# A change to a kernel

A Trainium2 kernel in raw Bass for eight cores. Each change is traced through the code before it is run; then its result is given, and at the end why.

## The inputs

From the reference program:

~~~python
kernel_name = 'mk_recurrent_d1_jaxref_1024_9d6f33'
def setup_inputs(seed: int = 0):
    np.random.seed(seed)
    _w = jnp.asarray
    def _L0_attn_setup():
        import jax, jax.numpy as jnp
        import numpy as np
        D_MODEL = 1024
        N_HEADS = 16
        D_K = D_MODEL // N_HEADS
        THETA = 10000.0
        EPS = 1e-08
        def _apply_rope(t):
            s = t.shape[-2]
            pos = jnp.arange(s, dtype=jnp.float32)
            kidx = jnp.arange(D_K // 2, dtype=jnp.float32)
            ang = pos[:, None] / THETA ** (2.0 * kidx / D_K)
            cos, sin = (jnp.cos(ang), jnp.sin(ang))
            x1 = t[..., 0::2]
            x2 = t[..., 1::2]
            r1 = cos * x1 - sin * x2
            r2 = sin * x1 + cos * x2
            return jnp.stack([r1, r2], axis=-1).reshape(t.shape)
        def _my_softmax(x, axis):
            m = jnp.max(x, axis=axis, keepdims=True)
            e = jnp.exp(x - m)
            return e / (jnp.sum(e, axis=axis, keepdims=True) + EPS)
        key = jax.random.key(seed)
        ks = jax.random.split(key, 9)
        B, S = (4, 2048)
        x = jax.random.normal(ks[0], (B, S, D_MODEL), dtype=jnp.float32)
        scale = 0.02
        Wq = jax.random.normal(ks[1], (D_MODEL, D_MODEL), dtype=jnp.float32) * scale
        Wk = jax.random.normal(ks[2], (D_MODEL, D_MODEL), dtype=jnp.float32) * scale
        Wv = jax.random.normal(ks[3], (D_MODEL, D_MODEL), dtype=jnp.float32) * scale
        Wo = jax.random.normal(ks[4], (D_MODEL, D_MODEL), dtype=jnp.float32) * scale
        bq = jax.random.normal(ks[5], (D_MODEL,), dtype=jnp.float32) * scale
        bk = jax.random.normal(ks[6], (D_MODEL,), dtype=jnp.float32) * scale
        bv = jax.random.normal(ks[7], (D_MODEL,), dtype=jnp.float32) * scale
        bo = jax.random.normal(ks[8], (D_MODEL,), dtype=jnp.float32) * scale
        return {'x': x, 'Wq': Wq, 'bq': bq, 'Wk': Wk, 'bk': bk, 'Wv': Wv, 'bv': bv, 'Wo': Wo, 'bo': bo}
    _L0_attn_in = _L0_attn_setup()
    def _L0_ffn_setup():
        import jax, jax.numpy as jnp
        import numpy as np
        DIM = 1024
        HIDDEN = 3072
        SCALE = 1.0 / 127.0
        def _dequant(w_int, dtype):
            return w_int.astype(dtype) * jnp.asarray(SCALE, dtype)
        key = jax.random.key(seed)
        k_x, k_g, k_u, k_d = jax.random.split(key, 4)
        x = jax.random.normal(k_x, (4, 2048, DIM), dtype=jnp.float32)
        w_gate = jax.random.randint(k_g, (HIDDEN, DIM), -127, 128, dtype=jnp.int32)
        w_up = jax.random.randint(k_u, (HIDDEN, DIM), -127, 128, dtype=jnp.int32)
        w_down = jax.random.randint(k_d, (DIM, HIDDEN), -127, 128, dtype=jnp.int32)
        return {'x': x, 'w_gate': w_gate, 'w_up': w_up, 'w_down': w_down}
    _L0_ffn_in = _L0_ffn_setup()
    _d = {
        "L0_attn_x": _L0_attn_in["x"],
        "L0_attn_Wq": _L0_attn_in["Wq"],
        "L0_attn_bq": _L0_attn_in["bq"],
        "L0_attn_Wk": _L0_attn_in["Wk"],
        "L0_attn_bk": _L0_attn_in["bk"],
        "L0_attn_Wv": _L0_attn_in["Wv"],
        "L0_attn_bv": _L0_attn_in["bv"],
        "L0_attn_Wo": _L0_attn_in["Wo"],
        "L0_attn_bo": _L0_attn_in["bo"],
        "L0_ffn_w_gate": _L0_ffn_in["w_gate"],
        "L0_ffn_w_up": _L0_ffn_in["w_up"],
        "L0_ffn_w_down": _L0_ffn_in["w_down"],
    }
    _x0 = _d["L0_attn_x"]
    _d["L0_attn_x"] = jax.random.normal(jax.random.fold_in(jax.random.key(seed), 1), (8, 4096, 1024), dtype=_x0.dtype)
    del _x0
    return _d
~~~

## The kernel

This version passes the check below. Parts that the changes do not touch are left out, as marked.

~~~python
import contextlib
import numpy as np
import ml_dtypes
import concourse.bass as bass
import concourse.mybir as mybir
from concourse.bass_utils import run_bass_kernel_spmd
F32 = mybir.dt.float32
BF16 = mybir.dt.bfloat16
I32 = mybir.dt.int32
AF = mybir.ActivationFunctionType
ALU = mybir.AluOpType
D = 1024
NH = 16
DK = 64
NG = 8
HID = 3072
NHC = HID // 128
NDC = D // 128
NWT = 2 * NHC + 3 * NDC
SWAP = [(i + 16) % 32 for i in range(32)]
def key_tiles(it, i):
    if i < 4 * it:
        return [(i, 512, 0, 0)]
    return {0: [(4 * it, 512, 0, 0)],
            1: [(4 * it + 1, 384, 128, 0), (4 * it + 3, 128, 384, 384)],
            2: [(4 * it + 2, 256, 256, 0)]}[i - 4 * it]
def context_blocks(it):
    return [[i, i + 1] for i in range(0, 4 * it, 2)] + [[4 * it, 4 * it + 1, 4 * it + 2]]
VSLOT = (0, 1, 2, 3, 0, 1, 3, 2)
NROPED = 4
CROSS = 230
class Plan:
    def __init__(self, nIT):
# ... lines 34 to 39 left out
        for s, (g, it, i) in enumerate(self.steps):
            if i == 0:
                self.first[g, it] = s
        self.pieces, self.block_steps, self.freed, self.group_end, self.half_last = [], [], {}, {}, set()
        halves = nblock = 0
        for G, (g, it) in enumerate(self.order):
            blocks = context_blocks(it)
            b = self.first[g, it]
            for n, block in enumerate(blocks):
                for k in range(2):
                    for i in block:
                        self.pieces.append((b + i, k ^ (nblock & 1), halves, n == 0 and k == 0 and i == 0,
                                            n == len(blocks) - 1, i == block[0], k == 0 and i == block[0]))
                        self.block_steps.append((b + block[0], b + block[-1]))
                    self.half_last.add(len(self.pieces) - 1)
                    halves += 1
                for i in block:
                    self.freed[b + i] = halves
                nblock += 1
            self.group_end[G] = halves
# ... lines 60 to 62 left out
    def last_step(self, g, it):
        return self.first[g, it] + 4 * it + 2
    def _order(self, nIT):
# ... lines 66 to 78 left out
        for kind, g, tt, _ in f[self.npre:]:
            if g == 0:
                due[kind, g, tt, 0], early[kind, g, tt, 0] = 6 if kind == "P" else 8, -1
            elif kind == "V":
                used = [g_old for g_old in range(2 * g) for v in (2 * g, 2 * g + 1) if VSLOT[g_old] == VSLOT[v]]
                early[kind, g, tt, 0] = max([self.last_step(g_old, nIT - 1) + 7 for g_old in used] + [-1])
                begin, end = max(early[kind, g, tt, 0], self.first[2 * g - 2, 0]), self.first[2 * g, 0] - 8
                due[kind, g, tt, 0] = begin + (tt + 1) * (end - begin) // nIT - 20
            else:
                due[kind, g, tt, 0] = self.first[g, tt] - 40
                G = self.pos[g, tt]
                early[kind, g, tt, 0] = max([self.last_step(g - 2, nIT - 1) + 2 if g > 1 else -1]
                                            + [self.last_step(*self.order[G - 8]) + 2 if G >= 8 else -1])
        f[self.npre:] = sorted(f[self.npre:], key=lambda a: due[a])
        self.fill = f
        self.due, self.early = [due[a] for a in f[self.npre:]], [early[a] for a in f[self.npre:]]
        run = 1 << 30
        for k in reversed(range(len(self.due))):
            run = min(run, self.due[k])
            self.due[k] = run
        self.at = {k: n for n, k in enumerate(f)}
    def _columns(self, s):
        return sum(w for _, w, _, _ in key_tiles(self.steps[s][1], self.steps[s][2]))
    def _rehearse(self):
        n = self.n
        unit, to_act, to_pe, evict_f, evict_c = 216, 290, 120, 2200, 2500
        exp_done, ended, self.items = {}, {}, {}
        self.fill_done, self.evict_at, self.ends_at = {}, {}, {}
        pe = act = f_free = c_free = credit = 0.0
        pi = fi = units = 0
        left = len(self.due) * 16
        s = -1
        while s + 1 < n or pi < len(self.pieces) or fi < len(self.due):
            if s + 1 < n:
                cols = self._columns(s + 1)
                pe = max(pe, exp_done[s - 1] + to_pe if s >= 1 else 0) + unit * cols / 512
                begin = max(act, pe + to_act, ended[self.freed[s - 9] - 1] + 170 + to_act if s >= 9 else 0)
                act = begin + (921 if cols == 512 else 510)
                exp_done[s + 1] = begin + (1024 if cols == 512 else 600)
            limit = exp_done[s] + to_pe if 0 <= s and s + 2 < n else (1e12 if s >= 0 else 400)
            rate = max([((k + 1 - fi) * 16 - units) / max(self.due[k] - s - 2 * (k - fi), 3)
                        for k in range(fi, len(self.due))] + [0.0])
            credit = min(credit + rate, 8.0)
            slot = self.items.setdefault(s, [])
            while pi < len(self.pieces) or fi < len(self.due):
                late = f_ok = c_at = None
                if pi < len(self.pieces):
                    p, way, half, first, last, begins, _ = self.pieces[pi]
                    oldest, newest = self.block_steps[pi]
                    late = oldest <= s - 8
                    if newest <= s:
                        c_at = exp_done[newest] + to_pe + (1000 if last else 0)
                        if first and half:
                            c_at = max(c_at, c_free)
                        if begins and half and way != self.pieces[pi - 1][1]:
                            c_at = max(c_at, ended[half - 1] + CROSS)
                if not late and pe + unit / 2 >= limit + (unit if fi < len(self.due) and self.due[fi] <= s else 0):
                    break
                f_at = max(f_free, pe) if fi < len(self.due) and self.early[fi] <= s else None
                if late or (c_at is not None and c_at <= pe and s - oldest >= 7):
                    pick = "c"
                elif f_at is not None and f_at <= pe and credit >= 1:
                    pick = "f"
                elif c_at is not None and c_at <= pe:
                    pick = "c"
                elif f_at is not None and f_at <= pe and (credit > -8 or s + 2 >= n):
                    pick = "f"
                else:
                    wake = min([a for a in (c_at, f_at if credit > -8 else None) if a is not None] + [1e13])
                    if wake >= limit:
                        break
                    pe = max(pe + 1, wake)
                    continue
                slot.append(pick)
                if pick == "c":
                    pe = max(pe, c_at) + unit * self._columns(p) / 512
                    if pi in self.half_last:
                        ended[half] = pe
                        if half + 1 in self.group_end.values():
                            G = [G for G, e in self.group_end.items() if e == half + 1][0]
                            self.ends_at.setdefault(s, []).append(G)
                            c_free = pe + evict_c
                    pi += 1
                else:
# ... lines 163 to 165 left out
                    if units == 16:
                        nth = self.npre + fi
                        self.fill_done.setdefault(s, []).append(nth)
                        slow = pe + to_act > exp_done[s] - 500 if s >= 0 else True
                        self.evict_at.setdefault(s + 1 if slow else s, []).append(nth)
                        f_free = pe + evict_f
                        fi, units = fi + 1, 0
            s += 1
        assert fi == len(self.due) and pi == len(self.pieces), (fi, pi)
        self.last_slot = s
        self.length = act
    def _vector_jobs(self):
        cost = {"Q": [700, 420, 420, 530], "N": [710, 710, 360, 815, 860, 690]}
        cost["K"] = cost["Q"]
        arrive = []
        evicted = {n: s for s, l in self.evict_at.items() for n in l}
        ends = {G: s for s, l in self.ends_at.items() for G in l}
        for n, s in evicted.items():
            kind, g, tt, _ = self.fill[n]
            if kind == "P":
                nxt = [evicted[k] - 1 for k in range(n + 1, len(self.fill)) if self.fill[k][0] == "P"]
                end = min(nxt[:1] + [self.first[g, tt] - 3])
                arrive += [(s, end, n, "Q"), (s, end, n, "K")]
        for tt in range(NROPED, self.nIT - 1):
            n, end = self.at["P", 0, tt, 0], self.first[0, tt] - 4
            arrive += [(end - 20, end, n, "Q"), (end - 20, end, n, "K")]
        for G, s in ends.items():
            arrive.append((s + 1, ends.get(G + 1, 1 << 30) - 1, G, "N"))
        arrive.sort(key=lambda a: (a[0], a[1], a[2], a[3] != "Q"))
        self.jobs, self.jobs_ops, self.norm_slot = [], {}, {}
        fixed = {}
        for n, s in evicted.items():
            fixed[s] = fixed.get(s, 0) + 1500
        for s in ends.values():
            fixed[s] = fixed.get(s, 0) + 1400
        for s, (g, it, i) in enumerate(self.steps):
            if i >= 4 * it:
                fixed[s] = fixed.get(s, 0) + 300
        self.rope_at = {}
        for tt in range(NROPED):
            self.rope_at["Q", 0, tt], self.rope_at["K", 0, tt] = 2 * tt, 2 * tt + 1
        now, op, credit, waiting = None, 0, 0.0, []
        for s in range(-1, self.last_slot + 14):
            credit = min(max(credit + 920 - fixed.get(s, 0), 100), 600)
            while arrive and arrive[0][0] <= s:
                waiting.append(arrive.pop(0))
            while now or waiting:
                urgent = any(a[1] <= s for a in waiting + ([now] if now else []))
                if credit <= 0 and not urgent:
                    break
                if not now:
                    now = min(waiting, key=lambda a: (a[1], a[2], a[3] != "Q"))
                    waiting.remove(now)
                    self.jobs.append((now[3], now[2]))
                    if now[3] != "N":
                        _, g, tt, _ = self.fill[now[2]]
                        self.rope_at[now[3], g, tt] = len(self.rope_at)
                credit -= cost[now[3]][op]
                self.jobs_ops[s] = self.jobs_ops.get(s, 0) + 1
                op += 1
                if op == len(cost[now[3]]):
                    if now[3] == "N":
                        self.norm_slot[now[2]] = s
                    now, op = None, 0
        assert not (arrive or waiting or now)
        self.store_at = {}
        for G, s in self.norm_slot.items():
            self.store_at.setdefault(s + 1, []).append(G)
def build_program(S):
    nIT = S // 512
    nRT = S // 128
    nJT = S // 128
    plan = Plan(nIT)
    NSTEP = plan.n
    NGRP = NG * nIT
    NFILL = len(plan.fill)
    NROPE = len(plan.rope_at)
    NPRE = plan.npre
    SLOTS = range(-1, plan.last_slot + 15)
    nc = bass.Bass("TRN2", target_bir_lowering=False)
    xin = nc.dram_tensor("x", [S, D], F32, kind="ExternalInput").ap()
    wq_l = nc.dram_tensor("wq_l", [NG, 128, D], F32, kind="ExternalInput").ap()
    wk_l = nc.dram_tensor("wk_l", [NG, 128, D], F32, kind="ExternalInput").ap()
    wv_l = nc.dram_tensor("wv_l", [NG // 2, 128, 2 * D], F32, kind="ExternalInput").ap()
    wo_l = nc.dram_tensor("wo_l", [128, NDC * D], F32, kind="ExternalInput").ap()
    bq_l = nc.dram_tensor("bq_l", [128, NG], F32, kind="ExternalInput").ap()
    bk_l = nc.dram_tensor("bk_l", [128, NG], F32, kind="ExternalInput").ap()
    bo_l = nc.dram_tensor("bo_l", [1, D], F32, kind="ExternalInput").ap()
    bv_l = nc.dram_tensor("bv_l", [1, D], F32, kind="ExternalInput").ap()
    ctab_d = nc.dram_tensor("ctab", [128, S], BF16, kind="ExternalInput").ap()
    stab_d = nc.dram_tensor("stab", [128, S], BF16, kind="ExternalInput").ap()
    tri_d = nc.dram_tensor("tri", [128, 256], BF16, kind="ExternalInput").ap()
    id_d = nc.dram_tensor("ident", [128, 128], BF16, kind="ExternalInput").ap()
    wf_l = nc.dram_tensor("wf_l", [NWT, 128, D], I32, kind="ExternalInput").ap()
    wsc = nc.dram_tensor("wsc", [NWT, 128, D], BF16, kind="Internal").ap()
    ctx_d = nc.dram_tensor("ctx_d", [nIT, 128, NG, 512], BF16, kind="Internal").ap()
    out_d = nc.dram_tensor("out", [S, D], F32, kind="ExternalOutput").ap()
    stack = contextlib.ExitStack()
    with stack:
        sb = lambda name, shape, dt: stack.enter_context(nc.sbuf_tensor(name, shape, dt)).ap()
        sem = lambda name: stack.enter_context(nc.semaphore(name))
        xnT = sb("xnT", [128, NDC * S], BF16)
        tabs = sb("tabs", [128, 2 * S], BF16)
        QK = sb("QK", [128, 8 * 512 + 2 * S], BF16)
        VT = sb("VT", [128, 3 * nJT * 192], BF16)
        PR = sb("PR", [128, 10 * 1024], BF16)
        wqk = sb("wqk", [128, 6 * 1024], BF16)
        rsc = sb("rsc", [128, 4 * 512], BF16)
        lnx = sb("lnx", [128, 9 * 1024], BF16)
        nrm = sb("nrm", [128, 4 * 1024], BF16)
        cbs = sb("cbs", [128, 1024], BF16)
        bvb = sb("bvb", [128, 512], F32)
        tri = sb("tri_s", [128, 256], BF16)
        idn = sb("id_s", [128, 128], BF16)
        bqs = sb("bqs", [128, NG], F32)
        bks = sb("bks", [128, NG], F32)
        lnst = sb("lnst", [128, 24], F32)
        lnag = sb("lnag", [128, nRT * 2], F32)
        lnlg = sb("lnlg", [128, nRT], F32)
        lnsc = sb("lnsc", [128, nRT], F32)
        lnbi = sb("lnbi", [128, nRT], F32)
        rden = sb("rden", [128, 16], F32)
        epsv = sb("epsv", [128, 1], F32)
        ctab, stab = tabs[:, 0:S], tabs[:, S:2 * S]
        Qs = [QK[:, i * 512:(i + 1) * 512] for i in range(8)]
        Ks = [QK[:, 4096 + i * S:4096 + (i + 1) * S] for i in range(2)]
        Vs = [VT[:, i * nJT * 192:(i + 1) * nJT * 192] for i in range(3)] + [lnx[:, 0:nJT * 192]]
        P = [PR[:, i * 1024:(i + 1) * 1024] for i in range(10)]
        wq_s = [wqk[:, i * 1024:(i + 1) * 1024] for i in range(2)]
        wk_s = [wqk[:, 2048 + i * 1024:2048 + (i + 1) * 1024] for i in range(2)]
        wv_s = wqk[:, 4096:6144]
        qe = [rsc[:, i * 512:(i + 1) * 512] for i in range(2)]
        qs = [rsc[:, 1024 + i * 512:1024 + (i + 1) * 512] for i in range(2)]
        xl = [buf[:, i * 2048:(i + 1) * 2048].bitcast(F32)
              for buf, n in ((lnx, 3), (Vs[2], 3), (PR, 5), (nrm, 1)) for i in range(n)]
        xnb = [lnx[:, 6144 + i * 1024:6144 + (i + 1) * 1024] for i in range(3)] + [cbs]
        NX = 12
        UA, UB, TD, RB = [nrm[:, i * 1024:(i + 1) * 1024].bitcast(F32) for i in range(4)]
        cb = [cbs[:, i * 512:(i + 1) * 512] for i in range(2)]
        NW = 9
        W = [lnx[:, i * 1024:(i + 1) * 1024] for i in range(NW)]
        wo_s = tabs
        ctile = [wqk[:, 0:4096], Vs[1][:, 0:4096]]
        hid = QK[:, 0:NHC * 512]
        xr = [Vs[k][:, i * 2048:(i + 1) * 2048].bitcast(F32) for k in (0, 2) for i in range(3)]
        bob = PR[:, 0:2048].bitcast(F32)
        osum = [PR[:, 2048 + i * 1024:3072 + i * 1024].bitcast(F32) for i in range(2)]
        sgr = [PR[:, 4096 + i * 512:4096 + (i + 1) * 512] for i in range(4)]
        gdn = [rsc[:, i * 512:(i + 1) * 512] for i in range(4)]
        SS = stack.enter_context(nc.psum_tensor("SS", [128, 2048], F32)).ap()
        CC = stack.enter_context(nc.psum_tensor("CC", [128, 1024], F32)).ap()
        FF = stack.enter_context(nc.psum_tensor("FF", [128, 1024], F32)).ap()
        Sl = [SS[:, i * 1024:(i + 1) * 1024] for i in range(2)]
        C = [CC[:, i * 512:(i + 1) * 512] for i in range(2)]
        F = [FF[:, i * 512:(i + 1) * 512] for i in range(2)]
        F_bf = [f.bitcast(BF16) for f in F]
        bank = F + [SS[:, i * 512:(i + 1) * 512] for i in range(4)] + C
        pre = [SS[:, 0:1024], FF, SS[:, 1024:2048], CC]
        s_pev = [sem(f"s_pev{i}") for i in range(4)]
        s_id, s_tab = sem("s_id"), [sem(f"s_tab{i}") for i in range(nIT)]
# ... lines 326 to 334 left out
        s_qk, s_exp, s_mask = sem("s_qk"), sem("s_exp"), sem("s_mask")
        s_ctx, s_cev = sem("s_ctx"), sem("s_cev")
        s_den, s_rec, s_rb, s_cn = sem("s_den"), sem("s_rec"), sem("s_rb"), sem("s_cn")
        s_cst = [sem("s_cst0"), sem("s_cst1")]
        s_conv = sem("s_conv")
# ... lines 340 to 349 left out
        xnT3 = xnT.rearrange("p (a s) -> p a s", a=NDC, s=S)
        V4 = [v.rearrange("p (t b c) -> p t b c", t=nJT, b=3, c=64) for v in Vs]
        tri3 = tri.rearrange("p (h c) -> p h c", h=2, c=128)
        P3 = [p.rearrange("p (h c) -> p h c", h=2, c=512) for p in P]
        Sl3 = [p.rearrange("p (h c) -> p h c", h=2, c=512) for p in Sl]
        TD3 = TD.rearrange("p (b c) -> p b c", b=16, c=32)
        RB3 = RB.rearrange("p (b c) -> p b c", b=16, c=32)
        def tokens_done(rt):
            return 2 * plan.at["T", 0, rt // 4, rt % 4 // 2] + rt % 2 + 1
        def masks_before(g, it):
            return plan.pos[g, it] * 3
        with nc.Block() as block:
            @block.gpsimd
            def _(pool):
# ... lines 364 to 377 left out
                for s in SLOTS:
                    for n in plan.fill_done.get(s - 3, []):
                        kind, g, tt, _ = plan.fill[n]
                        if kind == "V" and tt == nIT - 1 and 2 * g + 2 < NG:
# ... lines 382 to 395 left out
                def load_context(t):
                    G = (NG - 1) * nIT + t
                    pool.wait_ge(s_cst[G % 2], 16 * (G // 2 + 1))
                    pool.wait_ge(s_cst[(G - 1) % 2], 16 * ((G - 1) // 2 + 1))
                    if t == 0:
                        pool.wait_ge(s_fill, 2 * NFILL)
                    elif t == 1:
                        pool.wait_ge(s_ctx, 2 * plan.group_end[NGRP - 1])
                    else:
                        pool.wait_ge(s_o, 8 * (t - 1))
                    pool.dma_start(out=ctile[t % 2], in_=ctx_d[t].rearrange("p g c -> p (g c)")).then_inc(s_ct[t % 2], 16)
                def load_x(rt):
                    if rt >= 6:
                        pool.wait_ge(s_st[rt % 6], 32 * (rt // 6))
                    pool.dma_start(out=xr[rt % 6], in_=xin[rt * 128:(rt + 1) * 128, :]).then_inc(s_xr[rt % 6], 16)
                def store(rt, half):
                    cols = slice(half * 512, half * 512 + 512)
                    pool.dma_start(out=out_d[rt * 128:(rt + 1) * 128, cols], in_=xr[rt % 6][:, cols]).then_inc(s_st[rt % 6], 16)
                load_context(0)
                pool.wait_ge(s_ctx, 2 * plan.group_end[NGRP - 1])
                pool.dma_start(out=bob, in_=bo_l.broadcast_to([128, D])).then_inc(s_bo, 16)
                for rt in range(6):
# ... lines 418 to 434 left out
            def _(sp):
                def load_x(rt):
                    if rt >= NX:
                        sp.wait_ge(s_xnb, rt - NX + 1)
                    sp.dma_start(out=xl[rt % NX], in_=xin[rt * 128:(rt + 1) * 128, :]).then_inc(s_x[rt % NX], 16)
                def load_tables(tt):
                    cols = slice(tt * 512, tt * 512 + 512)
                    sp.dma_start(out=ctab[:, cols], in_=ctab_d[:, cols]).then_inc(s_tab[tt], 16)
                    sp.dma_start(out=stab[:, cols], in_=stab_d[:, cols]).then_inc(s_tab[tt], 16)
                def load_bias(u):
                    sp.dma_start(out=bvb[:, u % 2 * 256:u % 2 * 256 + 256],
                                 in_=bv_l[:, u * 256:u * 256 + 256].broadcast_to([128, 256])).then_inc(s_bv[u % 2], 16)
                def load_weight(n):
                    if n >= NW:
                        sp.wait_ge(s_wdone, n - NW + 1)
                    sp.dma_start(out=W[n % NW], in_=wsc[n % NWT]).then_inc(s_w[n % NW], 16)
                sp.dma_start(out=idn, in_=id_d).then_inc(s_id, 16)
                for rt in range(4):
                    load_x(rt)
                for dst, src in ((bqs, bq_l), (bks, bk_l), (tri, tri_d)):
                    sp.dma_start(out=dst, in_=src).then_inc(s_small, 16)
                load_bias(0)
                for rt in range(4, nRT):
                    load_x(rt)
                for tt in range(nIT):
                    load_tables(tt)
                load_bias(1)
                for s in SLOTS:
                    for n in plan.evict_at.get(s - 2, []):
                        kind, g, tt, _ = plan.fill[n]
                        if kind == "V" and tt == nIT - 1 and 2 * g + 4 < NG:
                            sp.wait_ge(s_fev, 2 * (n - NPRE) + 2)
                            load_bias(g + 2)
                    for G in plan.store_at.get(s, []):
                        g, it = plan.order[G]
                        sp.wait_ge(s_cn, 2 * G + 2)
                        sp.dma_start(out=ctx_d[it][:, g, :], in_=cb[G % 2]).then_inc(s_cst[G % 2], 16)
                    if s == NSTEP - 30:
                        sp.wait_ge(s_conv, 16 * NWT)
                        sp.wait_ge(s_fill, 2 * NPRE)
                        sp.wait_ge(s_ctx, 2 * plan.group_end[plan.pos[NG - 2, nIT - 1]])
                        for n in range(NW):
                            load_weight(n)
                for n in range(NW, nIT * NWT):
                    load_weight(n)
                for half in range(2):
                    for rt in range(nRT - 4, nRT):
                        cols = slice(half * 512, half * 512 + 512)
                        sp.wait_ge(s_add, 8 * (nIT - 1) + 4 * half + rt - (nRT - 4) + 1)
                        sp.dma_start(out=out_d[rt * 128:(rt + 1) * 128, cols], in_=xr[rt % 6][:, cols]).then_inc(s_end, 16)
                sp.wait_ge(s_end, 128)
            @block.tensor
            def _(pe):
                def half_rows(h, out, w, x, start, stop):
                    r = slice(64 * h, 64 * h + 64)
                    return pe.matmul(out, w[r], x[r], start=start, stop=stop, skip_group_check=True,
                                     tile_position=(64 * h, 0))
                def fill():
                    halves_done = 0
                    for n, (kind, g, tt, half) in enumerate(plan.fill):
# ... lines 495 to 525 left out
                        for second in range(2):
# ... lines 527 to 529 left out
                            for d in range(NDC):
                                start, stop = not second and d == 0, second == 1 and d == NDC - 1
                                if kind == "V":
                                    x = wv_s[:, d * 256:(d + 1) * 256]
# ... lines 534 to 554 left out
                for s in SLOTS:
                    if 0 <= s + 1 < NSTEP:
# ... lines 557 to 564 left out
                        q = Qs[plan.pos[g, it] % 8]
                        for k, (j, w, r, off) in enumerate(tiles):
                            for h in range(2):
                                mm = pe.matmul(Sl[(s + 1) % 2][:, h * 512 + off:h * 512 + off + w],
                                               Ks[g % 2][64 * h:64 * h + 64, j * 128:(j + 1) * 128],
                                               q[64 * h:64 * h + 64, r:r + w],
# ... lines 571 to 574 left out
                    for item in plan.items.get(s, []):
                        if item == "f":
                            next(filler)
                            continue
                        p, way, half, first, last, begins, new = plan.pieces[piece]
                        g, it, i = plan.steps[p]
                        G = plan.pos[g, it]
                        if begins and not new:
                            pe.wait_ge(s_ctx, 2 * half)
                        if first and G > 0:
                            pe.wait_ge(s_cev, 2 * G)
                        elif first:
                            pe.wait_ge(s_pev[3], 2 * len(range(3, NPRE, 4)))
                        if first and it == 0 and g in (0, 2):
                            pe.wait_ge(s_one, 5 if g == 2 else 3)
                        if new and last:
                            pe.wait_ge(s_mask, masks_before(g, it) + 3)
                            if g % 2 == 0 and plan.at["V", g // 2, it, 0] >= NPRE:
                                pe.wait_ge(s_fev, 2 * (plan.at["V", g // 2, it, 0] - NPRE) + 2)
                        elif new:
                            pe.wait_ge(s_exp, p + 2)
                        for j, w, r, off in key_tiles(it, i):
                            for h in range(2):
                                mm = half_rows(h ^ way, C[h][:, r:r + w],
                                               Vs[VSLOT[g]][:, j * 192 + 64 * h:j * 192 + 64 * h + 128],
                                               P[p % 10][:, h * 512 + off:h * 512 + off + w],
                                               first, False)
                                if piece in plan.half_last and j == key_tiles(it, i)[-1][0]:
                                    mm.then_inc(s_ctx, 1)
                        piece += 1
                def group_bank(n):
                    if n < 2:
                        pe.wait_ge(s_fev, 2 * (NFILL - NPRE))
                    elif n < 6:
                        pe.wait_ge(s_exp, NSTEP)
                    elif n < 8:
                        pe.wait_ge(s_cev, 2 * NGRP)
                    else:
                        t, k = divmod(n - 8, 64)
                        if k < 48 and k % 2 == 0:
                            pe.wait_ge(s_sg, NHC * t + k // 2 + 1)
                        elif k < 48:
                            pe.wait_ge(s_h, NHC * t + k // 2 + 1)
                        elif k % 8 < 4:
                            pe.wait_ge(s_g2, 8 * t + 4 * ((k - 48) // 8) + k % 4 + 1)
                        else:
                            pe.wait_ge(s_oev, 8 * t + 4 * ((k - 48) // 8) + k % 4 + 1)
                    return bank[n % 8]
# ... lines 623 to 661 left out
            def _(act):
                act.wait_ge(s_one, 1)
                def scale(rt):
                    act.wait_ge(s_aggr, rt + 2)
                    act.activation(lnlg[:, rt:rt + 2], lnag3[:, rt:rt + 2, 1], AF.Ln, bias=epsv).then_inc(s_lnl, 1)
                    act.wait_ge(s_lnl, rt // 2 + 1)
                    act.activation(lnsc[:, rt:rt + 2], lnlg[:, rt:rt + 2], AF.Exp, scale=-0.5).then_inc(s_rstd, 1)
                def norm(rt):
                    act.wait_ge(s_nmr, rt // 2 + 1)
                    if rt >= 4:
                        act.wait_ge(s_fill, tokens_done(rt - 4))
                    act.activation(xnb[rt % 4], xl[rt % NX], AF.Identity, bias=lnbi[:, rt:rt + 1],
                                   scale=lnsc[:, rt:rt + 1]).then_inc(s_xnb, 1)
                def tokens_evict(rt):
                    n = plan.at["T", 0, rt // 4, rt % 4 // 2]
                    act.wait_ge(s_fill, tokens_done(rt))
                    b = pre[n % 4][:, rt % 2 * 512:rt % 2 * 512 + 512].bitcast(BF16)
                    act.activation(xnT4[:, :, rt, :], b.rearrange("p (a c) -> p a c", a=NDC, c=128),
                                   AF.Copy).then_inc(s_pev[n % 4], 1)
                def keys_evict(tt):
                    n = plan.at["P", 0, tt, 0]
                    act.wait_ge(s_fill, 2 * n + 2)
                    act.activation(Ks[0][:, tt * 512:tt * 512 + 512], pre[n % 4][:, 512:1024], AF.Identity,
                                   bias=bks[:, 0:1]).then_inc(s_pev[n % 4], 1)
                for q in range(2 * nIT + 2):
                    if q < 2 * nIT:
                        scale(2 * q)
                    if 1 <= q <= 2 * nIT:
                        norm(2 * q - 2)
                        norm(2 * q - 1)
                    if q >= 2:
                        tokens_evict(2 * q - 4)
                        if q % 2 == 0:
                            tokens_evict(2 * q - 3)
                    if q >= 5 and q % 2 == 1:
                        if q == 5:
                            act.wait_ge(s_small, 48)
                        keys_evict((q - 5) // 2)
                for s in range(NSTEP):
                    g, it, i = plan.steps[s]
                    act.wait_ge(s_qk, 2 * s + 2)
                    if s >= 10 and (s == 10 or plan.freed[s - 10] > plan.freed[s - 11]):
                        act.wait_ge(s_ctx, 2 * plan.freed[s - 10])
                    w = 256 if i == 4 * it + 2 else 512
                    act.activation(P3[s % 10][:, :, 0:w], Sl3[s % 2][:, :, 0:w], AF.Exp,
                                   scale=0.125).then_inc(s_exp, 1)
                for t in range(nIT):
                    for hc in range(NHC):
                        n = NHC * t + hc
                        act.wait_ge(s_wdone, NWT * t + 2 * hc + 1)
                        if n >= 4:
                            act.wait_ge(s_h, n - 3)
                        elif n == 0:
                            act.wait_ge(s_ctx, 2 * plan.group_end[NGRP - 1])
                        act.activation(sgr[n % 4], bank[2 * hc % 8], AF.Silu,
                                       scale=1.0 / 127.0).then_inc(s_sg, 1)
                    for half in range(2):
                        for r in range(4):
                            n = 8 * t + 4 * half + r
                            if r < 3:
                                act.wait_ge(s_d, 6 * t + 3 * half + r + 1)
                            else:
                                act.wait_ge(s_wdone, NWT * t + 2 * NHC + 12 * half + 12)
                            if n >= 4:
                                act.wait_ge(s_gate, n - 3)
                            else:
                                act.wait_ge(s_rope, NROPE)
                            act.activation(gdn[n % 4], bank[r], AF.Silu,
                                           scale=1.0 / (127.0 * 127.0)).then_inc(s_g2, 1)
            @block.vector
            def _(dve):
                def mask(s):
                    g, it, i = plan.steps[s]
                    p = P3[s % 10]
                    dve.wait_ge(s_exp, s + 1)
                    m = dve.tensor_mul(p[:, :, 0:128], p[:, :, 0:128], tri3)
                    if i == 4 * it + 1:
                        m = dve.tensor_mul(p[:, :, 384:512], p[:, :, 384:512], tri3)
                    m.then_inc(s_mask, 1)
                def context_evict(G):
                    if G > 0:
                        dve.wait_ge(s_cn, 2 * G)
                    for h, u in ((0, UA), (1, UB)):
                        dve.wait_ge(s_ctx, 2 * plan.group_end[G])
                        dve.tensor_copy(u, C[h]).then_inc(s_cev, 1)
                def normalize(G):
                    dve.wait_ge(s_cev, 2 * G + 2)
                    dve.transpose(TD[0:64, :], UA[64:128, :]).then_inc(s_den, 1)
                    yield
                    dve.transpose(TD[64:128, :], UB[0:64, :]).then_inc(s_den, 1)
                    yield
                    dve.wait_ge(s_den, 2 * G + 2)
                    dve.reciprocal(rden, TD3[:, :, 0]).then_inc(s_rec, 1)
                    yield
                    dve.wait_ge(s_rec, G + 1)
                    dve.transpose(RB3, rden.unsqueeze(2).broadcast_to([128, 16, 32])).then_inc(s_rb, 1)
                    yield
                    dve.wait_ge(s_rb, G + 1)
                    if G >= 2:
                        dve.wait_ge(s_cst[G % 2], 16 * (G // 2))
                    dve.tensor_mul(cb[G % 2][0:64, :], UA[0:64, :], RB[0:64, :]).then_inc(s_cn, 1)
                    yield
                    dve.tensor_mul(cb[G % 2][64:128, :], UB[64:128, :], RB[64:128, :]).then_inc(s_cn, 1)
                    yield
                def values_evict(n, both, done):
                    _, g, tt, _ = plan.fill[n]
                    ps = both.rearrange("p (r g h c) -> p r g h c", r=4, g=2, h=2, c=64)
                    for gi in range(2):
                        v = 2 * g + gi
                        if tt == 0:
                            for old in range(v):
                                if VSLOT[old] == VSLOT[v] and VSLOT[v] not in VSLOT[old + 1:v]:
                                    dve.wait_ge(s_ctx, 2 * plan.group_end[plan.pos[old, nIT - 1]])
                            if gi == 0:
                                dve.wait_ge(s_bv[g % 2], 16 * (g // 2 + 1))
                                if g < 2:
                                    dve.wait_ge(s_one, 2 * g + 3)
                        bias = bvb[:, v % 4 * 128:v % 4 * 128 + 128].rearrange("p (h c) -> p h c", h=2, c=64)
                        dve.tensor_add(V4[VSLOT[v]][:, 4 * tt:4 * tt + 4, 0:3:2, :], ps[:, :, gi, :, :],
                                       bias.unsqueeze(1).broadcast_to([128, 4, 2, 64])).then_inc(done, 1)
                def fill_evict(n):
                    kind, g, tt, _ = plan.fill[n]
                    dve.wait_ge(s_fill, 2 * n + 2)
                    if kind == "V":
                        values_evict(n, FF, s_fev)
                    else:
                        for k, (what, bias) in enumerate((("Q", bqs), ("K", bks))):
                            before = [a for a in plan.fill[NPRE:n] if a[0] == "P"]
                            if before:
                                dve.wait_ge(s_rope, plan.rope_at[what, before[-1][1], before[-1][2]] + 1)
                            dve.tensor_scalar(qe[k], F[k], bias[:, g:g + 1], None, ALU.add).then_inc(s_fev, 1)
                def rope(what, n):
                    _, g, tt, _ = plan.fill[n]
                    m = plan.rope_at[what, g, tt]
                    cols = slice(tt * 512, tt * 512 + 512)
                    if what == "Q":
                        G = plan.pos[g, tt]
# ... lines 799 to 823 left out
                def jobs():
                    for kind, n in plan.jobs:
                        yield from normalize(n) if kind == "N" else rope(kind, n)
                def ln_stats(rt):
                    q = rt
                    st = lnst[:, 12 * (rt % 2):12 * (rt % 2) + 12]
                    dve.wait_ge(s_x[rt % NX], 16 * (rt // NX + 1))
                    dve.bn_stats(st[:, 0:6], xl[rt % NX][:, 0:512]).then_inc(s_bn, 1)
                    dve.bn_stats(st[:, 6:12], xl[rt % NX][:, 512:1024]).then_inc(s_bn, 1)
                    dve.wait_ge(s_bn, 2 * rt + 2)
                    dve.bn_aggr(lnag[:, 2 * q:2 * q + 2], st).then_inc(s_aggr, 1)
                def ln_shift(rt):
                    dve.wait_ge(s_rstd, rt // 2 + 1)
                    dve.scalar_tensor_tensor(lnbi[:, rt:rt + 2], lnag3[:, rt:rt + 2, 0], -1.0, lnsc[:, rt:rt + 2],
                                             ALU.mult, ALU.mult).then_inc(s_nmr, 1)
                def queries_evict(tt):
                    n = plan.at["P", 0, tt, 0]
                    dve.wait_ge(s_fill, 2 * n + 2)
                    if tt == 0:
                        dve.wait_ge(s_small, 48)
                    dve.tensor_scalar(Qs[tt], pre[n % 4][:, 0:512], bqs[:, 0:1], None, ALU.add).then_inc(s_pev[n % 4], 1)
                def tokens_evict(rt):
                    n = plan.at["T", 0, rt // 4, rt % 4 // 2]
                    dve.wait_ge(s_fill, tokens_done(rt))
                    b = pre[n % 4][:, rt % 2 * 512:rt % 2 * 512 + 512].bitcast(BF16)
                    dve.tensor_copy(xnT4[:, :, rt, :], b.rearrange("p (a c) -> p a c", a=NDC, c=128)).then_inc(s_pev[n % 4], 1)
# ... lines 850 to 869 left out
                for s in SLOTS:
                    for n in plan.evict_at.get(s, []):
                        fill_evict(n)
                    for _ in range(plan.jobs_ops.get(s, 0)):
                        next(job)
                    if 0 <= s < NSTEP and plan.steps[s][2] >= 4 * plan.steps[s][1]:
                        mask(s)
                    for G in plan.ends_at.get(s, []):
                        context_evict(G)
                dve.wait_ge(s_ctx, 2 * plan.group_end[NGRP - 1])
                for t in range(nIT):
                    for hc in range(NHC):
# ... lines 882 to 905 left out
def _perm():
    idx = np.zeros(D, dtype=np.int64)
    for h in range(NH):
        for r in range(DK):
            idx[h * DK + r] = h * DK + 2 * (16 * (r // 32) + r % 16) + (r % 32) // 16
    return idx
def _host_prep(S, Wq, bq, Wk, bk, Wv, bv, Wo, bo, w_gate, w_up, w_down):
# ... lines 913 to 918 left out
    def lay(w, n, width):
        return np.ascontiguousarray(
            w.reshape(n, width, NDC, 128).transpose(0, 3, 2, 1)).reshape(n, 128, NDC * width)
# ... lines 922 to 935 left out
    kidx = np.arange(32, dtype=np.float32)
    ang = (pos[:, None] / (10000.0 ** (2.0 * kidx / 64.0))[None, :]).astype(np.float32)
    cp = np.cos(ang).T.astype(np.float32)
    sp = np.sin(ang).T.astype(np.float32)
# ... lines 940 to 947 left out
def kernel(L0_attn_x, L0_attn_Wq, L0_attn_bq, L0_attn_Wk, L0_attn_bk, L0_attn_Wv,
           L0_attn_bv, L0_attn_Wo, L0_attn_bo, L0_ffn_w_gate, L0_ffn_w_up,
           L0_ffn_w_down):
    x = np.asarray(L0_attn_x, dtype=np.float32)
    Bn, S, _ = x.shape
    shared = _host_prep(S, L0_attn_Wq, L0_attn_bq, L0_attn_Wk, L0_attn_bk,
                        L0_attn_Wv, L0_attn_bv, L0_attn_Wo, L0_attn_bo,
                        L0_ffn_w_gate, L0_ffn_w_up, L0_ffn_w_down)
    nc = build_program(S)
    in_maps = [dict(shared, x=np.ascontiguousarray(x[b])) for b in range(Bn)]
    res = run_bass_kernel_spmd(nc, in_maps, core_ids=list(range(Bn)))
    return np.stack([res.results[b]["out"] for b in range(Bn)], 0)
~~~

## The check

Each version is built for the chip and then run in the instruction-level simulator with its race detector on. The run must end, and the outputs must be finite and agree with the reference within bounds. A version can fail by a data race, a semaphore race, a deadlock, NaN or inf, wrong values, a read of memory that it has not written, or a refusal by the build. The simulator fills memory that was never written with NaN and refuses most reads of bytes that still belong to an earlier tile.

## Change 1, to the kernel above

~~~diff
--- before.py
+++ after.py
@@ -112,7 +112,7 @@
             if s + 1 < n:
                 cols = self._columns(s + 1)
                 pe = max(pe, exp_done[s - 1] + to_pe if s >= 1 else 0) + unit * cols / 512
-                begin = max(act, pe + to_act, ended[self.freed[s - 9] - 1] + 170 + to_act if s >= 9 else 0)
+                begin = max(act, pe + to_act, ended[self.freed[s - 8] - 1] + 170 + to_act if s >= 8 else 0)
                 act = begin + (921 if cols == 512 else 510)
                 exp_done[s + 1] = begin + (1024 if cols == 512 else 600)
             limit = exp_done[s] + to_pe if 0 <= s and s + 2 < n else (1e12 if s >= 0 else 400)
@@ -125,7 +125,7 @@
                 if pi < len(self.pieces):
                     p, way, half, first, last, begins, _ = self.pieces[pi]
                     oldest, newest = self.block_steps[pi]
-                    late = oldest <= s - 8
+                    late = oldest <= s - 7
                     if newest <= s:
                         c_at = exp_done[newest] + to_pe + (1000 if last else 0)
                         if first and half:
@@ -135,7 +135,7 @@
                 if not late and pe + unit / 2 >= limit + (unit if fi < len(self.due) and self.due[fi] <= s else 0):
                     break
                 f_at = max(f_free, pe) if fi < len(self.due) and self.early[fi] <= s else None
-                if late or (c_at is not None and c_at <= pe and s - oldest >= 7):
+                if late or (c_at is not None and c_at <= pe and s - oldest >= 6):
                     pick = "c"
                 elif f_at is not None and f_at <= pe and credit >= 1:
                     pick = "f"
@@ -190,7 +190,7 @@
             n, end = self.at["P", 0, tt, 0], self.first[0, tt] - 4
             arrive += [(end - 20, end, n, "Q"), (end - 20, end, n, "K")]
         for G, s in ends.items():
-            arrive.append((s + 1, ends.get(G + 1, 1 << 30) - 1, G, "N"))
+            arrive.append((s + 1, ends.get(G + 2, 1 << 30) - 1, G, "N"))
         arrive.sort(key=lambda a: (a[0], a[1], a[2], a[3] != "Q"))
         self.jobs, self.jobs_ops, self.norm_slot = [], {}, {}
         fixed = {}
@@ -268,11 +268,11 @@
         tabs = sb("tabs", [128, 2 * S], BF16)
         QK = sb("QK", [128, 8 * 512 + 2 * S], BF16)
         VT = sb("VT", [128, 3 * nJT * 192], BF16)
-        PR = sb("PR", [128, 10 * 1024], BF16)
+        PR = sb("PR", [128, 9 * 1024], BF16)
         wqk = sb("wqk", [128, 6 * 1024], BF16)
         rsc = sb("rsc", [128, 4 * 512], BF16)
         lnx = sb("lnx", [128, 9 * 1024], BF16)
-        nrm = sb("nrm", [128, 4 * 1024], BF16)
+        nrm = sb("nrm", [128, 5 * 1024], BF16)
         cbs = sb("cbs", [128, 1024], BF16)
         bvb = sb("bvb", [128, 512], F32)
         tri = sb("tri_s", [128, 256], BF16)
@@ -290,17 +290,19 @@
         Qs = [QK[:, i * 512:(i + 1) * 512] for i in range(8)]
         Ks = [QK[:, 4096 + i * S:4096 + (i + 1) * S] for i in range(2)]
         Vs = [VT[:, i * nJT * 192:(i + 1) * nJT * 192] for i in range(3)] + [lnx[:, 0:nJT * 192]]
-        P = [PR[:, i * 1024:(i + 1) * 1024] for i in range(10)]
+        P = [PR[:, i * 1024:(i + 1) * 1024] for i in range(9)]
         wq_s = [wqk[:, i * 1024:(i + 1) * 1024] for i in range(2)]
         wk_s = [wqk[:, 2048 + i * 1024:2048 + (i + 1) * 1024] for i in range(2)]
         wv_s = wqk[:, 4096:6144]
         qe = [rsc[:, i * 512:(i + 1) * 512] for i in range(2)]
         qs = [rsc[:, 1024 + i * 512:1024 + (i + 1) * 512] for i in range(2)]
         xl = [buf[:, i * 2048:(i + 1) * 2048].bitcast(F32)
-              for buf, n in ((lnx, 3), (Vs[2], 3), (PR, 5), (nrm, 1)) for i in range(n)]
+              for buf, n in ((lnx, 3), (Vs[2], 3), (PR, 4), (nrm, 2)) for i in range(n)]
         xnb = [lnx[:, 6144 + i * 1024:6144 + (i + 1) * 1024] for i in range(3)] + [cbs]
         NX = 12
-        UA, UB, TD, RB = [nrm[:, i * 1024:(i + 1) * 1024].bitcast(F32) for i in range(4)]
+        UA, UB = [[nrm[:, (2 * i + k) * 1024:(2 * i + k + 1) * 1024].bitcast(F32) for i in range(2)] for k in range(2)]
+        TD = nrm[:, 4096:5120].bitcast(F32)
+        RB = TD
         cb = [cbs[:, i * 512:(i + 1) * 512] for i in range(2)]
         NW = 9
         W = [lnx[:, i * 1024:(i + 1) * 1024] for i in range(NW)]
@@ -597,7 +599,7 @@
                             for h in range(2):
                                 mm = half_rows(h ^ way, C[h][:, r:r + w],
                                                Vs[VSLOT[g]][:, j * 192 + 64 * h:j * 192 + 64 * h + 128],
-                                               P[p % 10][:, h * 512 + off:h * 512 + off + w],
+                                               P[p % 9][:, h * 512 + off:h * 512 + off + w],
                                                first, False)
                                 if piece in plan.half_last and j == key_tiles(it, i)[-1][0]:
                                     mm.then_inc(s_ctx, 1)
@@ -700,10 +702,10 @@
                 for s in range(NSTEP):
                     g, it, i = plan.steps[s]
                     act.wait_ge(s_qk, 2 * s + 2)
-                    if s >= 10 and (s == 10 or plan.freed[s - 10] > plan.freed[s - 11]):
-                        act.wait_ge(s_ctx, 2 * plan.freed[s - 10])
+                    if s >= 9 and (s == 9 or plan.freed[s - 9] > plan.freed[s - 10]):
+                        act.wait_ge(s_ctx, 2 * plan.freed[s - 9])
                     w = 256 if i == 4 * it + 2 else 512
-                    act.activation(P3[s % 10][:, :, 0:w], Sl3[s % 2][:, :, 0:w], AF.Exp,
+                    act.activation(P3[s % 9][:, :, 0:w], Sl3[s % 2][:, :, 0:w], AF.Exp,
                                    scale=0.125).then_inc(s_exp, 1)
                 for t in range(nIT):
                     for hc in range(NHC):
@@ -732,23 +734,23 @@
             def _(dve):
                 def mask(s):
                     g, it, i = plan.steps[s]
-                    p = P3[s % 10]
+                    p = P3[s % 9]
                     dve.wait_ge(s_exp, s + 1)
                     m = dve.tensor_mul(p[:, :, 0:128], p[:, :, 0:128], tri3)
                     if i == 4 * it + 1:
                         m = dve.tensor_mul(p[:, :, 384:512], p[:, :, 384:512], tri3)
                     m.then_inc(s_mask, 1)
                 def context_evict(G):
-                    if G > 0:
-                        dve.wait_ge(s_cn, 2 * G)
-                    for h, u in ((0, UA), (1, UB)):
+                    if G > 1:
+                        dve.wait_ge(s_cn, 2 * G - 2)
+                    for h, u in ((0, UA[G % 2]), (1, UB[G % 2])):
                         dve.wait_ge(s_ctx, 2 * plan.group_end[G])
                         dve.tensor_copy(u, C[h]).then_inc(s_cev, 1)
                 def normalize(G):
                     dve.wait_ge(s_cev, 2 * G + 2)
-                    dve.transpose(TD[0:64, :], UA[64:128, :]).then_inc(s_den, 1)
+                    dve.transpose(TD[0:64, :], UA[G % 2][64:128, :]).then_inc(s_den, 1)
                     yield
-                    dve.transpose(TD[64:128, :], UB[0:64, :]).then_inc(s_den, 1)
+                    dve.transpose(TD[64:128, :], UB[G % 2][0:64, :]).then_inc(s_den, 1)
                     yield
                     dve.wait_ge(s_den, 2 * G + 2)
                     dve.reciprocal(rden, TD3[:, :, 0]).then_inc(s_rec, 1)
@@ -759,9 +761,9 @@
                     dve.wait_ge(s_rb, G + 1)
                     if G >= 2:
                         dve.wait_ge(s_cst[G % 2], 16 * (G // 2))
-                    dve.tensor_mul(cb[G % 2][0:64, :], UA[0:64, :], RB[0:64, :]).then_inc(s_cn, 1)
+                    dve.tensor_mul(cb[G % 2][0:64, :], UA[G % 2][0:64, :], RB[0:64, :]).then_inc(s_cn, 1)
                     yield
-                    dve.tensor_mul(cb[G % 2][64:128, :], UB[64:128, :], RB[64:128, :]).then_inc(s_cn, 1)
+                    dve.tensor_mul(cb[G % 2][64:128, :], UB[G % 2][64:128, :], RB[64:128, :]).then_inc(s_cn, 1)
                     yield
                 def values_evict(n, both, done):
                     _, g, tt, _ = plan.fill[n]
~~~

### Trace

1. The hunks, in order.
- `_rehearse`: `freed[s - 9]`/`s >= 9` become 8, `late` becomes `s - 7`, and the age test becomes 6.
- `_vector_jobs`: the deadline of job N(G) moves from `ends[G+1]-1` to `ends[G+2]-1`.
- `PR` goes from 10 to 9 slots, and `nrm` from 4096 to 5120 columns.
- `P` has 9 views. `xl` takes 4 from `PR` and 2 from `nrm`. `UA` and `UB` become pairs, `TD` moves to 4096:5120, and `RB = TD`.
- The PE context read, the ACT exp wait and write, and the DVE mask use `% 9`.
- `context_evict` waits `s_cn >= 2*G - 2` for G > 1. `normalize` indexes `UA[G % 2]` and `UB[G % 2]`.

2. Space and views. `PR` loses 2 KiB per partition and `nrm` gains 2 KiB, so the total is unchanged. `xl` counts 3+3+4+2 = 12 = `NX`. The last `PR` view ends at 8192 of 9216, and the last `nrm` view at 4096 of 5120. Late users of `PR` (`bob`, `osum`, `sgr`) end at 6144. All fit.

3. Does the pair layout overlap? `UA[i]` starts at 2i·1024 and `UB[i]` at (2i+1)·1024, giving UA 0 and 2048, UB 1024 and 3072. TD starts at 4096. They are disjoint.

4. Can `xl[10]` or `xl[11]` still be read when UA is written? With nRT = 32 their last rows are 22 and 23. ACT issues every `norm` before its first exp. `context_evict(0)` waits `s_ctx`, whose matmuls wait for masks and hence for exps. That chain closes it. `P[0]` is likewise written after ACT's own norms.

5. The 9-slot ring. Exp 9 writes slot 0 and waits `2 * plan.freed[0]`. Exp 10 waits only if `freed[1] > freed[0]`; otherwise the earlier wait stands. In the middle, exp s waits `freed[s-9]`, the last reader of that slot. The PE reader and the DVE mask use the same modulus. No stale index is left in the printed lines.

6. Can the ring deadlock? QK(s+2), issued in slot s+1, waits for exp(s), which needs the block of step s-9. In slot s every piece with `oldest <= s-7` is forced, and that block's oldest step is at most s-9. It is therefore queued earlier. The rehearsal's `ended[freed[s-8]-1]` needs blocks with oldest <= s-8, forced by slot s-1, so the key exists. Closed.

7. Can `context_evict(G)` wait on an N job that is behind it? It needs N(G-2), due at `ends[G]-1`. The scheduler keeps emitting while any deadline is `<= s`, and jobs precede `context_evict` within a slot. N(G-2) is issued first. Deadlines are monotone in G and ties go by G, so the `s_cn` count stays tied to G. At the tail, 13 slots remain with at least one op each for the six ops of the last N. `_order` is left out, so the exact positions are not formed.

8. Are the UA and UB reads protected? `context_evict(2)` writes `UA[0]` after `s_cn >= 2`, which is both multiplies of N(0). In a middle case, G = 20 waits for 38, the end of N(18), while N(19) uses the other pair. At the end, NGRP = 64: G = 63 waits 124, N(61) done. Closed. The output `cb[G % 2]` still waits on `s_cst`.

9. `RB = TD` inside one N. `reciprocal` reads `TD3`, and `s_rec >= G + 1` stands before the transpose that writes `RB3`. `s_rb` stands before the multiplies. Within one job the alias is ordered.

10. `RB = TD` between two jobs. The last reads in N(G-1) are `tensor_mul(cb..., RB[0:64, :])` and `RB[64:128, :]`. The first writes in N(G) are `transpose(TD[0:64, :], ...)` and then `TD[64:128, :]`, now the same bytes. Which wait separates them? N(G) starts with `s_cev >= 2*G + 2`. That covers the multiplies only if `context_evict(G)` was issued after them.

11. Formerly it always was: `context_evict(G)` waited `s_cn >= 2*G`. Now it waits for 2G-2, and N(G-1) may run past it until `ends[G+1]-1`. Does the plan use that freedom? One N costs 710+710+360+815+860+690 = 4145 against at most 920 new credit a slot, less mask and eviction costs. An `it = 0` group has three steps, so an N beside such a group tends to outlive the next group end.

12. Take that interleaving: `context_evict(G)` brings `s_cev` to 2G+2, then both multiplies of N(G-1) run, then N(G) begins. Its `s_cev` wait was met before the multiplies were issued. The next wait, `s_den`, comes after both writes. A mask between them waits only on `s_exp`, and an intervening rope (left out) or `context_evict(G+1)` could hide a given instance. Nothing requires either to be there.

13. Does the engine order itself close this? The Trainium skill's VectorE page calls the queue FIFO, but says a next op that is not held starts earlier, and that the flush is not a data-visibility fence. Its measured failures are read-after-write; the skill does not say that write-after-read is ordered without a semaphore. Values would probably survive, since the earlier op streams its inputs first. The race detector is a stricter matter. The old `s_cn` wait guarded exactly a same-engine write after a read.

14. Weighing. Ring, deadlines, pairs and views close. The one uncovered access is the TD transpose of N(G) over RB bytes read by N(G-1), whose only former ordering was the relaxed `s_cn` wait. It depends on the hidden group order and on the detector treating same-engine write-after-read as unordered. The forecast is a data race on the shared TD/RB bytes, with a pass the main alternative.

Verdict before the run: it fails with a data race (chance of passing: 42 in 100).

### Result

The version failed with a data race.

~~~text
RaceCondition: Single-core race (core 0)
WRITE(nrm) without proper synchronization with prior op READ(nrm) which is DVE instruction #364, but this WRITE is only synchronized with DVE instructions through #363.
Prior Instruction I-26363 : DVE TensorTensor out=[dt.bfloat16@cbs_set+512:[[1024, 64], [1, 512]]] in=[dt.float32@nrm_set+1024:[[2560, 64], [1, 512]], dt.float32@nrm_set+2048:[[2560, 64], [1, 512]]] op=AluOpType.mult  update:S[s_cn]++1
Current Instruction I-26366 : DVE StreamTranspose out=[dt.float32@nrm_set+2048:[[2560, 64], [1, 512]]] in=[dt.float32@nrm_set+163840:[[2560, 64], [1, 512]]]  update:S[s_den]++1
~~~

## Trying a fix

Steps 10 to 12 found it: I-26363 multiplies UA[1] by RB[0:64] into cb[1]; I-26366 transposes UA[0] into the same TD bytes, synchronized only through #363, before #364. A repair that awaits both multiplies before either transpose puts `s_cn >= 2 * G` at the head of `normalize`.

~~~diff
--- before.py
+++ after.py
@@ -748,4 +748,6 @@
                         dve.tensor_copy(u, C[h]).then_inc(s_cev, 1)
                 def normalize(G):
+                    if G > 0:
+                        dve.wait_ge(s_cn, 2 * G)
                     dve.wait_ge(s_cev, 2 * G + 2)
                     dve.transpose(TD[0:64, :], UA[G % 2][64:128, :]).then_inc(s_den, 1)
~~~

The wait covers both multiplies of the previous job, hence both halves of the shared TD and RB bytes. Those multiplies are earlier in the same DVE stream, so it cannot deadlock. It also orders successive s_cn increments, which the relaxed wait in `context_evict` needs. UA and UB keep their two-group freedom. The main remaining risk is a second fault in left-out lines that used the old slot or `nrm` layout. Chance of passing: 87 in 100.

The patched version passed the check.

The run confirms that the race is gone and that nothing it hid fails; the patched version was not run on a chip. The wait cures the ordering fault and keeps the paired UA and UB. It gives up a little: the first transpose also waits for the second multiply, whose RB half it does not touch. Separate RB columns would order the bytes too, but they cost 2 KiB more per partition. The printed SBUF tensors already take about 207.6 KiB at S = 4096, and the Trainium skill's SBUF page gives about 208 KiB as usable, so they would not fit without freeing space elsewhere. No run tested the forecast's point about `s_cn` increments alone. The printed code already orders them: each job's `s_den` wait counts transposes that follow the previous job's multiplies in the DVE stream, and it stands before the job's own multiplies.

## Why change 1 failed

By the message, a same-engine write after a read needs synchronization. Before the change two things protected these lines: `RB` had its own columns, and `context_evict(G)` waited for `s_cn >= 2 * G` before it raised the `s_cev` count that `normalize(G)` awaits.

On a chip the Trainium skill's VectorE model disagrees with the message. The second multiply starts at partition 64 after the first started at 0, so it is held until earlier Vector instructions finish, and the transpose comes later still. By that model the reported pair is safe; not run, and the skill calls it a model without a vendor document.

The trace in hindsight. Steps 10 to 12 decided it.

Step 11 is false in "at most 920 new credit a slot": `max(credit + 920 - fixed.get(s, 0), 100)` lifts a credit of -850 to 100, a gain of 950.

Step 13 is false in "VectorE page calls the queue FIFO": the PSUM and TensorE pages say it. Its claim that the skill "does not say that write-after-read is ordered without a semaphore" misses the VectorE page's rule for held instructions, which by that model orders this pair.

The failing run settles that the interleaving occurs and that the detector demands a semaphore here. The patched version's pass bears out what steps 5 to 8 held of the ring, the deadlines and the pairs, as far as the check reaches. Step 7 noted that `_order` is left out; step 12 guessed at intervening work.

To carry over. When two scratch buffers are merged and a wait is relaxed for double buffering in the same change, check the still single buffer: the next job's first write must be ordered after the previous job's last read of the same bytes, and this check asks for a wait or an explicit drain even when both are on one engine.
